# A change to a kernel

A Trainium2 kernel in raw Bass. Each change is traced through the code before it is run; then its result is given, and at the end why.

## The inputs

The reference program's inputs, by name, type and shape:

~~~text
x: float32 [16, 512, 64]
adj: float32 [16, 512, 512]
L1_gnn_W: float32 [64, 64]
L2_gnn_weight: float32 [4, 1, 64, 64]
L2_gnn_bias: float32 [1, 1, 64]
L3_gnn_weight: float32 [64, 64]
L3_gnn_bias: float32 [64]
~~~

## The kernel

This version passes the check below.

~~~python
import concourse.bass as bass
from concourse import mybir
from contextlib import ExitStack
F32 = mybir.dt.float32
F32R = mybir.dt.float32r
BF16 = mybir.dt.bfloat16
ALU = mybir.AluOpType
ACT = mybir.ActivationFunctionType
AX = mybir.AxisListType
SLOTS = 4
EPS = 1e-5
MEAN, LINEAR, CHEB0, XT, CHEB1, CHEB2, CONV = STAGES = range(7)
NORMS = (MEAN, LINEAR, CHEB2, CONV)
PARTS = (MEAN, CHEB0, CHEB1, CHEB2)
FEEDS = {MEAN: LINEAR, LINEAR: CHEB0, CHEB0: CHEB1, CHEB1: CHEB2, CHEB2: CONV}
PASS = [(LINEAR, g) for g in range(SLOTS)] \
    + [(CHEB0, 0), (CHEB0, 1), (XT, 0), (CHEB0, 2), (XT, 1), (CHEB0, 3), (XT, 2), (XT, 3)] \
    + [(CHEB1, g) for g in range(SLOTS)] + [(CHEB2, g) for g in range(SLOTS)] \
    + [(CONV, 0), (CONV, 1), (CONV, 2), (MEAN, 0), (CONV, 3), (MEAN, 1), (MEAN, 2), (MEAN, 3)]
LAST_PASS = [step for step in PASS if step[0] != MEAN]
JOB_STEPS = [step for step in PASS if step[0] in (LINEAR, CHEB0, CHEB1, CONV)]
FIRST_STEPS = [(CONV, 0), (CONV, 1), (CONV, 2), (MEAN, 0)]
HANDED = [step for step in PASS if step[0] not in (XT, MEAN)] + [step for step in PASS if step[0] == MEAN]
SUM_STEPS = [step for step in PASS if step[0] in (LINEAR, CHEB0, CHEB1, CHEB2)]
def resnorm_kernel(nc, x, adj, w1, w2, b2, w3, b3, out):
    graphs, nodes, feat = x.shape
    P = 128
    tiles = nodes // P
    jobs = SLOTS * tiles
    groups = graphs // SLOTS
    wide = 2 * feat
    assert wide == P and graphs % SLOTS == 0
    a_view = adj.rearrange("b (t p) m -> b p t m", p=P)
    x_view = x.rearrange("b (t p) f -> b p t f", p=P)
    out_view = out.rearrange("b (t p) f -> b p t f", p=P)
    ctx = ExitStack()
    with ctx:
        def sb(name, shape, dt=F32):
            return ctx.enter_context(nc.sbuf_tensor(name, shape, dt))
        def sem(name):
            return ctx.enter_context(nc.semaphore(name))
        a_rows = [sb(f"a_rows{g}", [P, tiles, nodes]) for g in range(SLOTS)]
        at_hi = sb("at_hi", [P, 2, SLOTS, tiles, nodes], F32R)
        at_lo = sb("at_lo", [P, 2, SLOTS, tiles, nodes], F32R)
        centred = [sb(f"centred{g}", [P, tiles, feat]) for g in range(SLOTS)]
        xf = [sb(f"xf{g}", [P, tiles, feat]) for g in range(SLOTS)]
        xb = [sb(f"xb{g}", [P, tiles, feat]) for g in range(SLOTS)]
        x_over_d = [sb(f"x_over_d{g}", [P, tiles, feat]) for g in range(SLOTS)]
        dx = [sb(f"dx{g}", [P, tiles, feat]) for g in range(SLOTS)]
        operand = [sb(f"operand{g}", [P, tiles, wide], F32R) for g in range(SLOTS)]
        y = [sb(f"y{g}", [P, tiles, feat]) for g in range(SLOTS)]
        part = sb("part", [P, tiles, feat])
        hi_plus_lo = sb("hi_plus_lo", [P, tiles, feat])
        square = sb("square", [P, tiles, feat + 1])
        pt_sb = [sb(f"pt_sb{r}", [P, nodes]) for r in range(2)]
        summed = sb("summed", [P, nodes], BF16)
        cols = SLOTS * tiles
        rowsum = sb("rowsum", [P, cols])
        clipped = sb("clipped", [P, cols])
        inv_deg = sb("inv_deg", [P, cols])
        inv_sum = sb("inv_sum", [P, cols])
        d = sb("d", [P, cols])
        inv_d = sb("inv_d", [P, cols])
        feat_sum = sb("feat_sum", [P, cols])
        var_eps = sb("var_eps", [P, cols])
        rstd = sb("rstd", [P, cols])
        minus_half = sb("minus_half", [P, cols])
        ident = sb("ident", [P, P])
        fold_m = {s: sb(f"fold_m{s}", [P, wide]) for s in FEEDS.values()}
        fold_v0 = sb("fold_v0", [P, wide])
        w1_rows = sb("w1_rows", [feat, wide])
        w2_sb = sb("w2_sb", [P, 4, feat])
        b2_sb = sb("b2_sb", [P, 1, feat])
        b3_sb = sb("b3_sb", [P, 1, feat])
        w_sum = sb("w_sum", [P, 8])
        w_tmp = sb("w_tmp", [P, 2, feat])
        pt = [ctx.enter_context(nc.psum_tensor(f"pt{r}", [P, nodes], F32)) for r in range(2)]
        turned = [ctx.enter_context(nc.psum_tensor(f"turned{r}", [P, nodes], F32)) for r in range(2)]
        folded_banks = [ctx.enter_context(nc.psum_tensor(f"folded{g}", [P, nodes], F32))
                        for g in range(SLOTS)]
        folded = [bank[:, :].rearrange("p (t c) -> p t c", c=wide) for bank in folded_banks]
        first_banks = (turned[0], turned[1], folded_banks[2], folded_banks[3])
        a_loaded = [sem(f"a_loaded{g}") for g in range(SLOTS)]
        x_loaded = [sem(f"x_loaded{g}") for g in range(SLOTS)]
        xf_free = [sem(f"xf_free{g}") for g in range(SLOTS)]
        weights_loaded = sem("weights_loaded")
        turned_done = sem("turned_done")
        product_done = sem("product_done")
        fold_done = sem("fold_done")
        w1_turned = sem("w1_turned")
        at_hi_done = sem("at_hi_done")
        rows_summed = sem("rows_summed")
        pt_copied = sem("pt_copied")
        squared = sem("squared")
        hi_done = sem("hi_done")
        at_lo_done = sem("at_lo_done")
        feat_summed = sem("feat_summed")
        centred_done = sem("centred_done")
        halves_added = sem("halves_added")
        part_done = sem("part_done")
        y_done = sem("y_done")
        cheb_done = sem("cheb_done")
        variance_done = sem("variance_done")
        norm_done = sem("norm_done")
        dx_done = sem("dx_done")
        lo_done = sem("lo_done")
        clip_done = sem("clip_done")
        stats_done = sem("stats_done")
        w1_copied = sem("w1_copied")
        eyes_done = sem("eyes_done")
        setup_done = sem("setup_done")
        ident_started = sem("ident_started")
        ident_done = sem("ident_done")
        rstd_done = sem("rstd_done")
        biased_done = sem("biased_done")
        over_d_done = sem("over_d_done")
        d_done = sem("d_done")
        inv_d_done = sem("inv_d_done")
        def is_first_mean(i, s):
            return s == MEAN and isinstance(i, int) and i == 0
        def pass_of(i, s):
            at = i - 1 if s == MEAN else i
            return at, LAST_PASS if isinstance(at, int) and at == groups - 1 else PASS
        def count_in_order(i, s, g, stages):
            if is_first_mean(i, s):
                return g + 1
            at, order = pass_of(i, s)
            index = [step for step in order if step[0] in stages].index((s, g))
            return at * sum(step[0] in stages for step in PASS) + SLOTS + index + 1
        def step_count(i, s, g):
            return count_in_order(i, s, g, STAGES)
        def bank_of(i, s, g):
            return g % 2 if is_first_mean(i, s) else pass_of(i, s)[1].index((s, g)) % 2
        def norm_count(i, s, g):
            return count_in_order(i, s, g, NORMS)
        def part_count(i, s, g):
            return count_in_order(i, s, g, PARTS)
        def handed_count(i, s, g):
            if is_first_mean(i, s):
                return SLOTS + g + 1
            return pass_of(i, s)[0] * len(HANDED) + 2 * SLOTS + HANDED.index((s, g)) + 1
        def operand_count(i, s, g):
            if is_first_mean(i, s):
                return g + 1
            source = {LINEAR: MEAN, CHEB0: LINEAR, CHEB1: CHEB0, CHEB2: CHEB1, CONV: CHEB2, MEAN: CONV}[s]
            return handed_count(i - 1 if s == MEAN else i, source, g)
        def cheb_count(i, s, g):
            return i * (2 * SLOTS) + (s == CHEB1) * SLOTS + g + 1
        def biased_count(i, s, g):
            return i * (2 * SLOTS) + (s == CHEB2) * SLOTS + g + 1
        def slot_count(i, g):
            return i * SLOTS + g + 1
        def job_count(i, job):
            return i * jobs + job + 1
        def cols_of(t, g):
            return t[:, g * tiles:(g + 1) * tiles]
        def by_row(t, g):
            return cols_of(t, g).unsqueeze(2).broadcast_to([P, tiles, feat])
        def steps_of(i, last_group):
            return [(i + 1 if s == MEAN else i, s, g) for s, g in (LAST_PASS if last_group else PASS)]
        def job_at(s, g, last_group, carriers=JOB_STEPS):
            if last_group or (s, g) not in carriers:
                return None
            return carriers.index((s, g))
        EYES = (CHEB0, CHEB1, CHEB2)
        SETUP_STEPS = 19
        block = ctx.enter_context(nc.Block())
        @block.sync
        def _(sp):
            def load_a(p, g):
                sp.dma_start(a_rows[g][:, :, :], a_view[p * SLOTS + g]).then_inc(a_loaded[g], 16)
            def load_x(p, g):
                sp.dma_start(centred[g][:, :, :], x_view[p * SLOTS + g]).then_inc(x_loaded[g], 16)
            def reload_a(p, slots=range(SLOTS)):
                for g in slots:
                    sp.wait_ge(turned_done, job_count(p - 1, g * tiles + tiles - 1))
                    sp.wait_ge(rows_summed, job_count(p - 1, g * tiles + tiles - 1))
                    load_a(p, g)
            def reload_x(p):
                sp.wait_ge(y_done, norm_count(p - 1, MEAN, SLOTS - 1))
                for g in range(SLOTS):
                    load_x(p, g)
            def store(i, slots=range(SLOTS)):
                for g in slots:
                    sp.wait_ge(norm_done, norm_count(i, CONV, g))
                    sp.dma_start(out_view[i * SLOTS + g], xf[g][:, :, :]).then_inc(xf_free[g], 16)
            sp.dma_start(w1_rows[:, 0:feat], w1).then_inc(weights_loaded, 16)
            sp.dma_start(w1_rows[:, feat:wide], w1).then_inc(weights_loaded, 16)
            for half in (0, feat):
                sp.dma_start(w2_sb[half:half + feat, :, :],
                              w2.rearrange("k o c d -> c (k o) d")).then_inc(weights_loaded, 16)
                sp.dma_start(fold_m[CONV][half:half + feat, 0:feat], w3).then_inc(weights_loaded, 16)
            sp.dma_start(b2_sb[:, 0, :], b2[0, 0, :].partition_broadcast(P)).then_inc(weights_loaded, 16)
            sp.dma_start(b3_sb[:, 0, :], b3.partition_broadcast(P)).then_inc(weights_loaded, 16)
            for g in range(SLOTS):
                load_x(0, g)
                load_a(0, g)
            reload_a(1)
            with sp.Fori(0, groups - 2) as i:
                reload_x(i + 1)
                reload_a(i + 2, range(SLOTS - 1))
                store(i, range(SLOTS - 1))
                reload_a(i + 2, (SLOTS - 1,))
                store(i, (SLOTS - 1,))
            reload_x(groups - 1)
            store(groups - 2)
            store(groups - 1)
            for g in range(SLOTS):
                sp.wait_ge(xf_free[g], 16 * groups + 16)
        @block.tensor
        def _(pe):
            def turn(p, job, banks=turned):
                g, c = job // tiles, job % tiles
                bank = banks[job % len(banks)]
                if c == 0:
                    pe.wait_ge(a_loaded[g], 16 * p + 16)
                if not isinstance(p, int) or job >= len(banks):
                    pe.wait_ge(at_lo_done, job_count(p, job) - len(banks))
                for t in range(tiles):
                    last = nc.tensor.transpose(bank[:, t * P:(t + 1) * P],
                                               a_rows[g][:, t, c * P:(c + 1) * P], ident[:, :])
                last.then_inc(turned_done, 1)
            def product(i, s, g):
                r = bank_of(i, s, g)
                if not isinstance(i, int) or s != MEAN or g >= 2:
                    pe.wait_ge(pt_copied, step_count(i, s, g) - 2)
                if s == XT:
                    pe.wait_ge(over_d_done, slot_count(i, g))
                    for u in range(tiles // 2):
                        last = nc.tensor.transpose(pt[r][:, u * P:(u + 1) * P],
                                                   x_over_d[g][:, 2 * u:2 * u + 2, :], ident[:, :])
                    last.then_inc(product_done, 1)
                    return
                if s == MEAN:
                    pe.wait_ge(at_lo_done, job_count(i, g * tiles + tiles - 1))
                pe.wait_ge(lo_done, operand_count(i, s, g))
                for c in range(tiles):
                    for a in (at_hi, at_lo):
                        last = nc.tensor.matmul(pt[r][:, :], operand[g][:, c, :], a[:, i % 2, g, c, :],
                                                start=(c == 0 and a is at_hi),
                                                stop=(c == tiles - 1 and a is at_lo))
                last.then_inc(product_done, 1)
            def fold(i, s, g):
                r = bank_of(i, s, g)
                pe.wait_ge(pt_copied, step_count(i, s, g))
                if (s, g) == (LINEAR, 0):
                    pe.wait_ge(setup_done, SETUP_STEPS)
                    pe.wait_ge(eyes_done, len(EYES))
                if s == XT:
                    pe.wait_ge(part_done, part_count(i, CHEB0, g))
                    for u in range(tiles // 2):
                        last = nc.tensor.matmul(folded[g][:, 2 * u:2 * u + 2, feat:wide],
                                                pt_sb[r][:, u * P:(u + 1) * P], fold_v0[:, :],
                                                start=False, stop=False, skip_group_check=True)
                    last.then_inc(fold_done, 1)
                    return
                if s == MEAN and not is_first_mean(i, s):
                    pe.wait_ge(y_done, norm_count(i - 1, CONV, g))
                for t in range(tiles):
                    if s == MEAN:
                        last = nc.tensor.transpose(folded[g][:, t, :], pt_sb[r][:, t * P:(t + 1) * P],
                                                   ident[:, :])
                        continue
                    last = nc.tensor.matmul(folded[g][:, t, :], pt_sb[r][:, t * P:(t + 1) * P],
                                            fold_m[s][:, :],
                                            start=(t == 0 and s not in (CHEB1, CHEB2)),
                                            stop=(t == tiles - 1), skip_group_check=True)
                last.then_inc(fold_done, 1)
            def turn_slot(g):
                for c in range(tiles):
                    turn(0, g * tiles + c, first_banks)
            pe.wait_ge(ident_done, 1)
            pe.wait_ge(weights_loaded, 16 * 8)
            nc.tensor.transpose(pt[1][:, 0:feat], w1_rows[:, :], ident[0:feat, 0:feat]).then_inc(w1_turned, 1)
            turn_slot(0)
            turn_slot(1)
            product(0, MEAN, 0)
            fold(0, MEAN, 0)
            turn_slot(2)
            pe.wait_ge(w1_copied, 1)
            product(0, MEAN, 1)
            fold(0, MEAN, 1)
            turn_slot(3)
            product(0, MEAN, 2)
            product(0, MEAN, 3)
            fold(0, MEAN, 2)
            def group(i, last_group):
                before = (i, MEAN, SLOTS - 1)
                for step in steps_of(i, last_group):
                    product(*step)
                    job = job_at(*step[1:], last_group)
                    if job is not None:
                        turn(i + 1, job)
                    fold(*before)
                    before = step
                if last_group:
                    fold(*before)
            with pe.Fori(0, groups - 1) as i:
                group(i, False)
            group(groups - 1, True)
        @block.scalar
        def _(act):
            def turned_hi(p, job, banks=turned):
                g, c = job // tiles, job % tiles
                act.wait_ge(turned_done, job_count(p, job))
                nc.scalar.activation(at_hi[:, p % 2, g, c, :], banks[job % len(banks)][:, :],
                                     ACT.Copy).then_inc(at_hi_done, 1)
            def sum_rows(p, job):
                g, t = job // tiles, job % tiles
                if t == 0:
                    act.wait_ge(a_loaded[g], 16 * p + 16)
                if g == 0 and t == 0 and not isinstance(p, int):
                    act.wait_ge(stats_done, p * SLOTS)
                    act.wait_ge(inv_d_done, p * SLOTS)
                if not (isinstance(p, int) and p == 0 and job == 0):
                    act.wait_ge(rows_summed, job_count(p, job) - 1)
                nc.scalar.activation(summed[:, :], a_rows[g][:, t, :], ACT.Copy,
                                     accum_out=rowsum[:, job:job + 1]).then_inc(rows_summed, 1)
            def copy_pt(i, s, g):
                r = bank_of(i, s, g)
                act.wait_ge(product_done, step_count(i, s, g))
                if not isinstance(i, int) or s != MEAN or g >= 2:
                    act.wait_ge(fold_done, step_count(i, s, g) - 2)
                n = nodes if s != XT else tiles // 2 * P
                nc.scalar.activation(pt_sb[r][:, 0:n], pt[r][:, 0:n], ACT.Copy).then_inc(pt_copied, 1)
            def square_y(i, s, g):
                act.wait_ge(y_done, norm_count(i, s, g))
                nc.scalar.activation(square[:, :, 0:feat], y[g][:, :, :], ACT.Square,
                                     scale=feat ** -0.5).then_inc(squared, 1)
            def hi_first(p, g):
                act.wait_ge(centred_done, slot_count(p, g))
                if not isinstance(p, int):
                    act.wait_ge(product_done, step_count(p - 1, CONV, g))
                nc.scalar.activation(operand[g][:, :, 0:feat], centred[g][:, :, :],
                                     ACT.Copy).then_inc(hi_done, 1)
            def hi(i, s, g):
                if s == LINEAR:
                    act.wait_ge(dx_done, slot_count(i, g))
                    src = dx[g]
                elif s in (CHEB0, CHEB1):
                    act.wait_ge(cheb_done, cheb_count(i, s, g))
                    src = xf[g]
                else:
                    act.wait_ge(norm_done, norm_count(i, s, g))
                    src = xf[g]
                act.wait_ge(product_done, step_count(i, s, g))
                nc.scalar.activation(operand[g][:, :, 0:feat], src[:, :, :], ACT.Copy).then_inc(hi_done, 1)
            def hi_slot(g):
                hi_first(0, g)
                for c in range(tiles):
                    turned_hi(0, g * tiles + c, first_banks)
            def sum_slot(g, rows=range(tiles)):
                for t in rows:
                    sum_rows(0, g * tiles + t)
            hi_slot(0)
            sum_slot(0)
            hi_slot(1)
            copy_pt(0, MEAN, 0)
            sum_slot(1)
            hi_slot(2)
            square_y(0, MEAN, 0)
            copy_pt(0, MEAN, 1)
            sum_slot(2, (0, 1))
            hi_slot(3)
            hi(0, MEAN, 0)
            sum_slot(2, (2, 3))
            copy_pt(0, MEAN, 2)
            square_y(0, MEAN, 1)
            sum_slot(3, (0, 1))
            copy_pt(0, MEAN, 3)
            hi(0, MEAN, 1)
            sum_slot(3, (2, 3))
            square_y(0, MEAN, 2)
            def group(i, last_group):
                steps_now = steps_of(i, last_group)
                def incoming(n):
                    copy_pt(*steps_now[n])
                    job = job_at(*steps_now[n][1:], last_group)
                    if job is not None:
                        turned_hi(i + 1, job)
                incoming(0)
                hi(i, MEAN, SLOTS - 2)
                square_y(i, MEAN, SLOTS - 1)
                incoming(1)
                before = (i, MEAN, SLOTS - 1)
                for n, step in enumerate(steps_now if last_group else steps_now[:-1]):
                    _, s, g = step
                    if s in NORMS and s not in PARTS:
                        square_y(*step)
                    if before[1] in FEEDS:
                        hi(*before)
                    slot = job_at(s, g, last_group, FIRST_STEPS)
                    if slot is not None:
                        hi_first(i + 1, slot)
                    if s in NORMS and s in PARTS:
                        square_y(*step)
                    if n + 2 < len(steps_now):
                        incoming(n + 2)
                    job = job_at(s, g, last_group, SUM_STEPS)
                    if job is not None:
                        sum_rows(i + 1, job)
                    before = step
            with act.Fori(0, groups - 1) as i:
                group(i, False)
            group(groups - 1, True)
        @block.vector
        def _(dve):
            count = [0]
            def setup(ins):
                count[0] += 1
                ins.then_inc(setup_done, 1)
                dve.wait_ge(setup_done, count[0])
            def sum_feat(p, g):
                dve.wait_ge(x_loaded[g], 16 * p + 16)
                nc.vector.tensor_reduce(cols_of(feat_sum, g), centred[g][:, :, :], AX.X, ALU.add)\
                    .then_inc(feat_summed, 1)
            def centre(p, g):
                dve.wait_ge(feat_summed, slot_count(p, g))
                nc.vector.scalar_tensor_tensor(centred[g][:, :, :], by_row(feat_sum, g), -1.0 / feat,
                                               centred[g][:, :, :], ALU.mult, ALU.add)\
                    .then_inc(centred_done, 1)
            def lo_first(p, g):
                dve.wait_ge(hi_done, operand_count(p, MEAN, g))
                nc.vector.tensor_tensor(operand[g][:, :, feat:wide], centred[g][:, :, :],
                                        operand[g][:, :, 0:feat].bitcast(F32), ALU.subtract)\
                    .then_inc(lo_done, 1)
            def turned_lo(p, job, banks=turned):
                g, c = job // tiles, job % tiles
                dve.wait_ge(at_hi_done, job_count(p, job))
                nc.vector.tensor_tensor(at_lo[:, p % 2, g, c, :], banks[job % len(banks)][:, :],
                                        at_hi[:, p % 2, g, c, :].bitcast(F32), ALU.subtract)\
                    .then_inc(at_lo_done, 1)
            def invert(p, slots):
                first, last = slots[0], slots[-1]
                own = slice(first * tiles, (last + 1) * tiles)
                dve.wait_ge(rows_summed, job_count(p, last * tiles + tiles - 1))
                nc.vector.tensor_scalar(clipped[:, own], rowsum[:, own], 1.0, None, ALU.max)\
                    .then_inc(clip_done, len(slots))
                nc.vector.reciprocal(inv_sum[:, own], rowsum[:, own])
                dve.wait_ge(clip_done, slot_count(p, last))
                nc.vector.reciprocal(inv_deg[:, own], clipped[:, own]).then_inc(stats_done, len(slots))
            def scale_fold(i, s, g):
                if s == MEAN and g > 0:
                    dve.wait_ge(y_done, norm_count(i, MEAN, g - 1))
                elif s in (CHEB0, CHEB1, CHEB2) and (s, g) != (CHEB0, 0):
                    of, slot = (s, g - 1) if g > 0 else (s - 1 if s == CHEB2 else CHEB0, SLOTS - 1)
                    if of == CHEB2:
                        dve.wait_ge(y_done, norm_count(i, of, slot))
                    else:
                        dve.wait_ge(cheb_done, cheb_count(i, of, slot))
                dve.wait_ge(fold_done, step_count(i, s, g))
                if s == MEAN:
                    nc.vector.tensor_reduce(hi_plus_lo[:, :, :],
                                            folded[g].rearrange("p t (h f) -> p t f h", h=2), AX.X,
                                            ALU.add).then_inc(halves_added, 1)
                elif s in (CHEB0, CHEB1):
                    factor = -1.0 if s == CHEB0 else -2.0
                    nc.vector.scalar_tensor_tensor(part[:, :, :], folded[g][:, :, 0:feat], factor,
                                                   by_row(inv_sum, g), ALU.mult, ALU.mult)\
                        .then_inc(part_done, 1)
                elif s == CHEB2:
                    nc.vector.scalar_tensor_tensor(part[:, :, :], folded[g][:, :, feat:wide], -1.0,
                                                   by_row(d, g), ALU.mult, ALU.mult).then_inc(part_done, 1)
            def add_residual(i, s, g):
                if s == MEAN:
                    dve.wait_ge(halves_added, slot_count(i, g))
                    dve.wait_ge(stats_done, slot_count(i, g))
                    nc.vector.tensor_tensor(part[:, :, :], hi_plus_lo[:, :, :], by_row(inv_deg, g),
                                            ALU.mult).then_inc(part_done, 1)
                if s in PARTS:
                    dve.wait_ge(part_done, part_count(i, s, g))
                if s in (CHEB0, CHEB1):
                    if s == CHEB0:
                        dve.wait_ge(biased_done, biased_count(i, LINEAR, g))
                        dve.wait_ge(over_d_done, slot_count(i, g))
                    nc.vector.tensor_tensor(xf[g][:, :, :], part[:, :, :], dx[g][:, :, :], ALU.add)\
                        .then_inc(cheb_done, 1)
                    return
                if s == CONV:
                    dve.wait_ge(biased_done, biased_count(i, CHEB2, g))
                own = part[:, :, :] if s in PARTS else folded[g][:, :, 0:feat]
                residual = {MEAN: centred, LINEAR: xf, CHEB2: xb, CONV: xb}[s][g]
                nc.vector.tensor_tensor(y[g][:, :, :], own, residual[:, :, :], ALU.add)\
                    .then_inc(y_done, 1)
            def read_fold(i, s, g):
                scale_fold(i, s, g)
                add_residual(i, s, g)
            def sum_squares(i, s, g):
                dve.wait_ge(squared, norm_count(i, s, g))
                nc.vector.tensor_reduce(cols_of(var_eps, g), square[:, :, :], AX.X, ALU.add)\
                    .then_inc(variance_done, 1)
            def normalise(i, s, g):
                dve.wait_ge(rstd_done, norm_count(i, s, g))
                if s == MEAN:
                    dve.wait_ge(xf_free[g], 16 * i + 16)
                nc.vector.tensor_tensor(xf[g][:, :, :], y[g][:, :, :], by_row(rstd, g), ALU.mult)\
                    .then_inc(norm_done, 1)
                if s == LINEAR:
                    dve.wait_ge(norm_done, norm_count(i, s, g))
                    dve.wait_ge(d_done, slot_count(i, g))
                    nc.vector.tensor_tensor(dx[g][:, :, :], xf[g][:, :, :], by_row(d, g), ALU.mult)\
                        .then_inc(dx_done, 1)
            def lo(i, s, g):
                dve.wait_ge(hi_done, handed_count(i, s, g))
                src = dx[g] if s == LINEAR else xf[g]
                nc.vector.tensor_tensor(operand[g][:, :, feat:wide], src[:, :, :],
                                        operand[g][:, :, 0:feat].bitcast(F32), ALU.subtract)\
                    .then_inc(lo_done, 1)
            for g in range(SLOTS):
                nc.vector.memset(xf[g][:, 0, 0:1], 0.0).then_inc(xf_free[g], 16)
            setup(nc.vector.memset(minus_half[:, :], -0.5))
            setup(nc.vector.memset(square[:, :, feat:feat + 1], EPS))
            for s in (LINEAR, CONV):
                setup(nc.vector.memset(fold_m[s][:, feat:wide], 0.0))
            setup(nc.vector.memset(fold_v0[:, :], 0.0))
            dve.wait_ge(ident_done, 1)
            for s in EYES:
                nc.vector.tensor_tensor(fold_m[s][:, 0:feat], ident[:, 0:feat], ident[:, feat:wide],
                                        ALU.add).then_inc(eyes_done, 1)
            sum_feat(0, 0)
            centre(0, 0)
            dve.wait_ge(weights_loaded, 16 * 8)
            w1_t = fold_m[LINEAR][:, 0:feat]
            dve.wait_ge(w1_turned, 1)
            nc.vector.tensor_copy(w1_t, pt[1][:, 0:feat]).then_inc(w1_copied, 1)
            dve.wait_ge(w1_copied, 1)
            w3_c = fold_m[CONV][:, 0:feat]
            nc.vector.tensor_reduce(w_sum[:, 0:4], w2_sb[:, :, :], AX.X, ALU.add)
            nc.vector.tensor_reduce(w_sum[:, 4:5], w1_t, AX.X, ALU.add)
            nc.vector.tensor_reduce(w_sum[:, 5:6], w3_c, AX.X, ALU.add)
            nc.vector.tensor_reduce(w_sum[:, 6:7], b2_sb[:, 0, :], AX.X, ALU.add)
            setup(nc.vector.tensor_reduce(w_sum[:, 7:8], b3_sb[:, 0, :], AX.X, ALU.add))
            setup(nc.vector.scalar_tensor_tensor(w2_sb[:, :, :], w_sum[:, 0:4].unsqueeze(2).broadcast_to([P, 4, feat]),
                                                 -1.0 / feat, w2_sb[:, :, :], ALU.mult, ALU.add))
            for n, w in enumerate((w1_t, w3_c, b2_sb[:, 0, :], b3_sb[:, 0, :])):
                setup(nc.vector.scalar_tensor_tensor(w, w_sum[:, 4 + n:5 + n].broadcast_to([P, feat]),
                                                     -1.0 / feat, w, ALU.mult, ALU.add))
            w_k = [w2_sb[:, k, :] for k in range(4)]
            v1, v2, v3 = (fold_m[s][:, feat:wide] for s in (CHEB0, CHEB1, CHEB2))
            setup(nc.vector.tensor_scalar(v3, w_k[3], 2.0, None, ALU.mult))
            setup(nc.vector.scalar_tensor_tensor(v2, w_k[3], 2.0, w_k[2], ALU.mult, ALU.add))
            setup(nc.vector.tensor_scalar(v2, v2, 2.0, None, ALU.mult))
            setup(nc.vector.scalar_tensor_tensor(w_tmp[:, 0, :], w_k[3], 3.0, w_k[1], ALU.mult, ALU.add))
            setup(nc.vector.scalar_tensor_tensor(v1, w_k[2], 2.0, w_tmp[:, 0, :], ALU.mult, ALU.add))
            setup(nc.vector.tensor_tensor(w_tmp[:, 0, :], w_k[0], w_k[1], ALU.add))
            setup(nc.vector.tensor_tensor(w_tmp[:, 1, :], w_k[2], w_k[3], ALU.add))
            for h in range(2):
                rows = slice(h * feat, (h + 1) * feat)
                ins = nc.vector.scalar_tensor_tensor(fold_v0[rows, rows], w_tmp[rows, 0, :], -1.0,
                                                     w_tmp[rows, 1, :], ALU.mult, ALU.subtract)
            setup(ins)
            assert count[0] == SETUP_STEPS, count[0]
            def split_first(g, columns=range(tiles)):
                for c in columns:
                    turned_lo(0, g * tiles + c, first_banks)
            lo_first(0, 0)
            split_first(0)
            sum_feat(0, 1)
            centre(0, 1)
            invert(0, (0,))
            lo_first(0, 1)
            split_first(1)
            sum_feat(0, 2)
            centre(0, 2)
            read_fold(0, MEAN, 0)
            lo_first(0, 2)
            split_first(2)
            sum_feat(0, 3)
            centre(0, 3)
            sum_squares(0, MEAN, 0)
            invert(0, (1,))
            lo_first(0, 3)
            split_first(3, (0, 1))
            normalise(0, MEAN, 0)
            split_first(3, (2, 3))
            lo(0, MEAN, 0)
            read_fold(0, MEAN, 1)
            invert(0, (2,))
            sum_squares(0, MEAN, 1)
            read_fold(0, MEAN, 2)
            normalise(0, MEAN, 1)
            lo(0, MEAN, 1)
            sum_squares(0, MEAN, 2)
            invert(0, (3,))
            read_fold(0, MEAN, 3)
            normalise(0, MEAN, 2)
            sum_squares(0, MEAN, 3)
            lo(0, MEAN, 2)
            def group(i, last_group):
                steps_now = steps_of(i, last_group)
                def split_job(n):
                    if n < len(steps_now):
                        job = job_at(*steps_now[n][1:], last_group)
                        if job is not None:
                            turned_lo(i + 1, job)
                split_job(0)
                before = (i, MEAN, SLOTS - 1)
                for n, step in enumerate(steps_now):
                    _, s, g = step
                    if s in PARTS:
                        scale_fold(*step)
                        if before[1] in NORMS:
                            normalise(*before)
                        add_residual(*step)
                    else:
                        if s != XT:
                            read_fold(*step)
                        if before[1] in NORMS:
                            normalise(*before)
                    if s in NORMS and s not in PARTS:
                        sum_squares(*step)
                    if before[1] in FEEDS:
                        lo(*before)
                    slot = job_at(s, g, last_group, FIRST_STEPS)
                    if slot is not None:
                        lo_first(i + 1, slot)
                    if s in NORMS and s in PARTS:
                        sum_squares(*step)
                    split_job(n + 1)
                    if s == XT and not last_group:
                        sum_feat(i + 1, g)
                        centre(i + 1, g)
                    if (s, g) == (CONV, 1) and not last_group:
                        invert(i + 1, range(SLOTS))
                    before = step
                if last_group:
                    normalise(*before)
            with dve.Fori(0, groups - 1) as i:
                group(i, False)
            group(groups - 1, True)
        @block.gpsimd
        def _(pool):
            nc.gpsimd.memset(ident[:, :], 0.0).then_inc(ident_started, 1)
            pool.wait_ge(ident_started, 1)
            nc.gpsimd.affine_select(out=ident[:, :], in_=ident[:, :], compare_op=ALU.not_equal, fill=1.0,
                                    base=0, pattern=[[-1, P]], channel_multiplier=1).then_inc(ident_done, 1)
            def root(p, g):
                pool.wait_ge(rows_summed, job_count(p, g * tiles + tiles - 1))
                if not isinstance(p, int):
                    pool.wait_ge(part_done, part_count(p - 1, CHEB2, g))
                nc.gpsimd.tensor_tensor(cols_of(d, g), cols_of(rowsum, g), cols_of(minus_half, g),
                                        ALU.pow).then_inc(d_done, 1)
                pool.wait_ge(d_done, slot_count(p, g))
                nc.gpsimd.tensor_tensor(cols_of(inv_d, g), cols_of(rowsum, g), cols_of(d, g),
                                        ALU.mult).then_inc(inv_d_done, 1)
            def root_var(i, s, g):
                pool.wait_ge(variance_done, norm_count(i, s, g))
                nc.gpsimd.tensor_tensor(cols_of(rstd, g), cols_of(var_eps, g), cols_of(minus_half, g),
                                        ALU.pow).then_inc(rstd_done, 1)
            def add_bias(i, s, g):
                bias = b2_sb if s == LINEAR else b3_sb
                if (s, g) == (LINEAR, 0):
                    pool.wait_ge(setup_done, SETUP_STEPS)
                pool.wait_ge(norm_done, norm_count(i, s, g))
                nc.gpsimd.tensor_tensor(xb[g][:, :, :], xf[g][:, :, :], bias[:, :, :].broadcast_to([P, tiles, feat]),
                                        ALU.add).then_inc(biased_done, 1)
            def over_d(i, g):
                pool.wait_ge(norm_done, norm_count(i, LINEAR, g))
                pool.wait_ge(inv_d_done, slot_count(i, g))
                nc.gpsimd.tensor_tensor(x_over_d[g][:, :, :], xf[g][:, :, :], by_row(inv_d, g), ALU.mult)\
                    .then_inc(over_d_done, 1)
            pool.wait_ge(setup_done, 2)
            root(0, 0)
            root(0, 1)
            root_var(0, MEAN, 0)
            root(0, 2)
            root_var(0, MEAN, 1)
            root_var(0, MEAN, 2)
            root_var(0, MEAN, 3)
            root(0, 3)
            def group(i, last_group):
                before = (i, MEAN, SLOTS - 1)
                for step in steps_of(i, last_group):
                    _, s, g = step
                    if before[1] == LINEAR:
                        over_d(i, before[2])
                    if before[1] in (LINEAR, CHEB2):
                        add_bias(*before)
                    if s in NORMS:
                        root_var(*step)
                    if s == CONV and not last_group:
                        root(i + 1, g)
                    before = step
            with pool.Fori(0, groups - 1) as i:
                group(i, False)
            group(groups - 1, True)
_INS = ['x', 'adj', 'L1_gnn_W', 'L2_gnn_weight', 'L2_gnn_bias', 'L3_gnn_weight', 'L3_gnn_bias']
_OUTS = [((16, 512, 64), 'float32')]
def kernel(**inputs):
    import numpy as _np
    import concourse.bacc as _bacc
    from concourse import mybir as _mybir
    from concourse.bass_utils import run_bass_kernel_spmd as _run
    nc = _bacc.Bacc("TRN2", target_bir_lowering=False, num_devices=1)
    arrays, args = {}, []
    for name in _INS:
        a = _np.ascontiguousarray(inputs[name])
        arrays[f"in_{name}_dram"] = a
        args.append(nc.dram_tensor(f"in_{name}_dram", a.shape, _mybir.dt.from_np(a.dtype), kind="ExternalInput").ap())
    for i, (shape, dtype) in enumerate(_OUTS):
        dt = _mybir.dt.from_np(_np.dtype(dtype))
        args.append(nc.dram_tensor(f"out_{i}_dram", shape, dt, kind="ExternalOutput").ap())
    resnorm_kernel(nc, *args)
    r = _run(nc, [arrays], core_ids=[0])
    got = tuple(r.results[0][f"out_{i}_dram"] for i in range(len(_OUTS)))
    return got[0]
~~~

## The check

Each version is built for the chip and then run in the instruction-level simulator with its race detector on. The run must end, and the outputs must be finite and agree with the reference within bounds. A version can fail by a data race, a semaphore race, a deadlock, NaN or inf, wrong values, a read of memory that it has not written, or a refusal by the build. The simulator fills memory that was never written with NaN and refuses most reads of bytes that still belong to an earlier tile.

## Change 1, to the kernel above

~~~diff
--- before.py
+++ after.py
@@ -9,18 +9,24 @@
 AX = mybir.AxisListType
 SLOTS = 4
 EPS = 1e-5
-MEAN, LINEAR, CHEB0, XT, CHEB1, CHEB2, CONV = STAGES = range(7)
+MEAN, LINEAR, CHEB0, XT, CHEB1, CHEB2, CONV = range(7)
+STAGES = (MEAN, LINEAR, CHEB0, XT, CHEB1, CHEB2, CONV)
 NORMS = (MEAN, LINEAR, CHEB2, CONV)
 PARTS = (MEAN, CHEB0, CHEB1, CHEB2)
 FEEDS = {MEAN: LINEAR, LINEAR: CHEB0, CHEB0: CHEB1, CHEB1: CHEB2, CHEB2: CONV}
 PASS = [(LINEAR, g) for g in range(SLOTS)] \
     + [(CHEB0, 0), (CHEB0, 1), (XT, 0), (CHEB0, 2), (XT, 1), (CHEB0, 3), (XT, 2), (XT, 3)] \
     + [(CHEB1, g) for g in range(SLOTS)] + [(CHEB2, g) for g in range(SLOTS)] \
-    + [(CONV, 0), (CONV, 1), (CONV, 2), (MEAN, 0), (CONV, 3), (MEAN, 1), (MEAN, 2), (MEAN, 3)]
+    + [(CONV, 0), (CONV, 1), (MEAN, 0), (CONV, 2), (MEAN, 1), (CONV, 3), (MEAN, 2), (MEAN, 3)]
 LAST_PASS = [step for step in PASS if step[0] != MEAN]
 JOB_STEPS = [step for step in PASS if step[0] in (LINEAR, CHEB0, CHEB1, CONV)]
-FIRST_STEPS = [(CONV, 0), (CONV, 1), (CONV, 2), (MEAN, 0)]
-HANDED = [step for step in PASS if step[0] not in (XT, MEAN)] + [step for step in PASS if step[0] == MEAN]
+FIRST_STEPS = [(CHEB2, 3), (CONV, 0), (MEAN, 0), (MEAN, 1)]
+FIRST = 7
+HANDED = []
+for before, step in zip(PASS[-1:] + PASS[:-1], PASS):
+    HANDED += [before] if before[0] in FEEDS else []
+    HANDED += [(FIRST, FIRST_STEPS.index(step))] if step in FIRST_STEPS else []
+HANDED = HANDED[1:] + HANDED[:1]
 SUM_STEPS = [step for step in PASS if step[0] in (LINEAR, CHEB0, CHEB1, CHEB2)]
 def resnorm_kernel(nc, x, adj, w1, w2, b2, w3, b3, out):
     graphs, nodes, feat = x.shape
@@ -138,12 +144,16 @@
         def handed_count(i, s, g):
             if is_first_mean(i, s):
                 return SLOTS + g + 1
-            return pass_of(i, s)[0] * len(HANDED) + 2 * SLOTS + HANDED.index((s, g)) + 1
+            at, order = pass_of(i, s)
+            handed = HANDED if order is PASS else [source for source in HANDED if source in LAST_PASS]
+            return at * len(HANDED) + 2 * SLOTS + handed.index((s, g)) + 1
         def operand_count(i, s, g):
-            if is_first_mean(i, s):
-                return g + 1
-            source = {LINEAR: MEAN, CHEB0: LINEAR, CHEB1: CHEB0, CHEB2: CHEB1, CONV: CHEB2, MEAN: CONV}[s]
-            return handed_count(i - 1 if s == MEAN else i, source, g)
+            if s == MEAN:
+                return g + 1 if is_first_mean(i, s) else handed_count(i - 1, FIRST, g)
+            source = {LINEAR: MEAN, CHEB0: LINEAR, CHEB1: CHEB0, CHEB2: CHEB1, CONV: CHEB2}[s]
+            if s == LINEAR and HANDED.index((MEAN, g)) < HANDED.index((FIRST, SLOTS - 1)):
+                return handed_count(i, MEAN, g) + (HANDED.index((FIRST, SLOTS - 1)) - HANDED.index((MEAN, g)))
+            return handed_count(i, source, g)
         def cheb_count(i, s, g):
             return i * (2 * SLOTS) + (s == CHEB1) * SLOTS + g + 1
         def biased_count(i, s, g):
@@ -462,6 +472,8 @@
                     nc.vector.scalar_tensor_tensor(part[:, :, :], folded[g][:, :, feat:wide], -1.0,
                                                    by_row(d, g), ALU.mult, ALU.mult).then_inc(part_done, 1)
             def add_residual(i, s, g):
+                if s in (LINEAR, CONV):
+                    dve.wait_ge(fold_done, step_count(i, s, g))
                 if s == MEAN:
                     dve.wait_ge(halves_added, slot_count(i, g))
                     dve.wait_ge(stats_done, slot_count(i, g))
@@ -482,9 +494,6 @@
                 residual = {MEAN: centred, LINEAR: xf, CHEB2: xb, CONV: xb}[s][g]
                 nc.vector.tensor_tensor(y[g][:, :, :], own, residual[:, :, :], ALU.add)\
                     .then_inc(y_done, 1)
-            def read_fold(i, s, g):
-                scale_fold(i, s, g)
-                add_residual(i, s, g)
             def sum_squares(i, s, g):
                 dve.wait_ge(squared, norm_count(i, s, g))
                 nc.vector.tensor_reduce(cols_of(var_eps, g), square[:, :, :], AX.X, ALU.add)\
@@ -562,7 +571,8 @@
             split_first(1)
             sum_feat(0, 2)
             centre(0, 2)
-            read_fold(0, MEAN, 0)
+            scale_fold(0, MEAN, 0)
+            add_residual(0, MEAN, 0)
             lo_first(0, 2)
             split_first(2)
             sum_feat(0, 3)
@@ -574,15 +584,18 @@
             normalise(0, MEAN, 0)
             split_first(3, (2, 3))
             lo(0, MEAN, 0)
-            read_fold(0, MEAN, 1)
+            scale_fold(0, MEAN, 1)
+            add_residual(0, MEAN, 1)
             invert(0, (2,))
             sum_squares(0, MEAN, 1)
-            read_fold(0, MEAN, 2)
+            scale_fold(0, MEAN, 2)
+            add_residual(0, MEAN, 2)
             normalise(0, MEAN, 1)
             lo(0, MEAN, 1)
             sum_squares(0, MEAN, 2)
             invert(0, (3,))
-            read_fold(0, MEAN, 3)
+            scale_fold(0, MEAN, 3)
+            add_residual(0, MEAN, 3)
             normalise(0, MEAN, 2)
             sum_squares(0, MEAN, 3)
             lo(0, MEAN, 2)
@@ -597,26 +610,31 @@
                 before = (i, MEAN, SLOTS - 1)
                 for n, step in enumerate(steps_now):
                     _, s, g = step
-                    if s in PARTS:
+                    reads_ahead = n + 1 < len(steps_now) and steps_now[n + 1][1] == MEAN
+                    if s in (CHEB0, CHEB1, CHEB2):
                         scale_fold(*step)
                         if before[1] in NORMS:
                             normalise(*before)
                         add_residual(*step)
                     else:
                         if s != XT:
-                            read_fold(*step)
+                            add_residual(*step)
                         if before[1] in NORMS:
                             normalise(*before)
-                    if s in NORMS and s not in PARTS:
+                    if s in (LINEAR, CONV):
                         sum_squares(*step)
+                    if reads_ahead and s == MEAN:
+                        scale_fold(*steps_now[n + 1])
                     if before[1] in FEEDS:
                         lo(*before)
                     slot = job_at(s, g, last_group, FIRST_STEPS)
                     if slot is not None:
                         lo_first(i + 1, slot)
-                    if s in NORMS and s in PARTS:
+                    if s in (CHEB2, MEAN):
                         sum_squares(*step)
                     split_job(n + 1)
+                    if reads_ahead and s != MEAN:
+                        scale_fold(*steps_now[n + 1])
                     if s == XT and not last_group:
                         sum_feat(i + 1, g)
                         centre(i + 1, g)
~~~

### Trace

1. Hunks in order.
 - Constants: `STAGES` becomes an explicit tuple. `PASS` tail becomes CONV0, CONV1, MEAN0, CONV2, MEAN1, CONV3, MEAN2, MEAN3. `FIRST_STEPS` becomes (CHEB2,3), (CONV,0), (MEAN,0), (MEAN,1). `HANDED` is rebuilt with FIRST = 7 entries.
 - `handed_count`, `operand_count`: values awaited on `hi_done` and `lo_done`.
 - `add_residual`: a `fold_done` wait for LINEAR and CONV. `read_fold` is deleted and its prologue calls expanded.
 - Vector `group`: the MEAN `scale_fold` (writes `hi_plus_lo`, reads `folded[g]`) moves one step earlier.

2. HANDED by hand. PASS indices: 0-3 LINEAR; 4 C0.0, 5 C0.1, 6 XT0, 7 C0.2, 8 XT1, 9 C0.3, 10 XT2, 11 XT3; 12-15 CHEB1; 16-19 CHEB2; 20 CONV0, 21 CONV1, 22 MEAN0, 23 CONV2, 24 MEAN1, 25 CONV3, 26 MEAN2, 27 MEAN3.
 The loop appends `before` (if in FEEDS), then FIRST, per step: M3, L0-L3 (steps 1-4), C0.0 (5), C0.1 (6), C0.2 (8), C0.3 (10), C1.0-3 (13-16), C2.0, C2.1, C2.2 (17-19), F0 at step 19, C2.3 at 20 then F1, step 22 gives only F2 (before is CONV1), step 23 gives M0, step 24 gives F3 (before is CONV2), step 25 M1, step 26 none, step 27 M2.
 Rotated: L0..L3, C0 x4, C1 x4, C2.0-2, F0, C2.3, F1, F2, M0, F3, M1, M2, M3. That is 24 entries, matching the old length 6x4.

3. Emission order against HANDED. Scalar `group` does `hi(before)`, then `hi_first` for the slot. Steps run over `steps_now[:-1]`, indices 0-26, with an opening `hi(i, MEAN, 2)` before the loop and (MEAN,3) as `before` at n=0.
 Step 27 is skipped, so M2 is issued at the next trip's opening: M2, then M3. Order: ..., M1 (25), M2, M3. It agrees.
 Vector runs all 28 steps, with `lo(before)` where `before` is in FEEDS: M2 at step 27, M3 at next n=0. It agrees.

4. Offset. Prologue `hi_done`: hi_first 0-3 and hi MEAN 0,1, so 6; the opening adds M2 (7) and M3 (8) of pass 0. Then L0 of pass 0 is 9 = 0*24+8+1. For the MEAN of pass 1, `pass_of` gives at=0; M0 index 19 gives 28.
 In the last pass, `handed` filters to L, C0, C1, C2 (16 entries), dropping F0: C2.3 gets index 15, matching a last pass that issues no FIRST.
 `pass_of(i, FIRST)` for i a symbolic register returns PASS; `handed_count(i-1, FIRST, g)` as PE calls `product(i+1, MEAN, g)` yields at=i. For the last group, MEAN is not a step, so it is not called. For `lo_first(p=i+1)`, `operand_count(i+1, MEAN, g)` gives the FIRST count of trip i. Consistent.
 `is_first_mean(i, FIRST)` is false, as needed.

5. Does `operand_count` for LINEAR need a correction? M0 (19) precedes F3 (20): the wait becomes M0 + 1, stricter. At runtime trip 0, at = i-1 = -1 gives -24+8+19+1+1 = 5, while the real M0 count in the prologue is 5.
 Let that be checked: `lo_first` 0-3 give 4, lo M0 5, M1 6, M2 7, M3 8. Formula M0 = -24+8+19+1 = 4, plus HANDED(F3)-HANDED(M0) = 1, giving 5. The others: M1 index 21 gives 6, M2 7, M3 8. The correction exists for precisely this.
 But `hi_done` for M0 is awaited through `handed_count` directly in `lo`: `lo(0, MEAN, 0)` uses the static form, 5. In the loop M0 of trip i is waited on as `lo(i+1, MEAN, 0)` with at=i, value 28 + 24i. Correct for the real order.
 For trip i>0, the LINEAR wait of M0+1 is F3's lo, issued before M1. Reached. In the last group `operand_count(groups-1, LINEAR, 0)` is also M0+1 with at=groups-2, already issued.

6. PE order: can the earlier MEANs deadlock? `fold(MEAN0)` comes after product(CONV2), turn, and waits `y_done` CONV0. `norm_count` uses the PASS index, NORMS order: L0-3, C2.0-3, CONV0, CONV1, M0, CONV2, M1, CONV3, M2, M3. Vector emits y in `add_residual` in step order, so the count fits.
 `product(MEAN0)` at step 22 waits `at_lo_done` of job 3 of pass i+1 and FIRST 0's lo. FIRST 0 lo is at vector step 19; fine. MEAN1 at 24 needs F1 (vector step 20). MEAN2 at 26 needs F2 (vector step 22). MEAN3 at 27 needs F3 (vector step 24).
 JOB_STEPS: L 0-3, C0 4-7, C1 8-11, CONV0..3 12-15. MEAN2 needs job 11. MEAN3 needs job 15, carried at step 25, whose `split_job` runs at vector n=24. Before product 27 PE needs folds up to step 25, with vector step 24 needing folded MEAN1 only. Fine.

7. Vector's read-ahead. At step 21 (CONV1), end: `scale_fold(MEAN0)` waits `fold_done` of step 22. PE `fold(22)` follows product(23) and turn job 14. product(23)=CONV2 waits lo of C2.2, issued at vector step 19; `pt_copied` of step 21.
 turn job 14 waits `at_lo_done` for job 12, split at n=19. fold(22) waits `y_done` CONV0 (vector step 20) and copy_pt(22), which scalar runs as incoming(22) at its n=20, after square_y(CONV0), hi(C2.3), hi_first(1).
 Copying step 23 is not required for fold 22. Scalar's incoming(21) includes turned_hi job 13, needing turn 13 after product 21: available.
 `split_job(n+1)` at vector n=21 is for step 22, no job. So vector at 21's end waits fold 22, with nothing it owes still pending. PE product(23) needs bank 1: `pt_copied` for step 21. Satisfied.

8. Step 22 on vector: `add_residual(MEAN0)` waits `halves_added`, `stats_done`. `stats_done` for pass i+1 comes from `invert` at (CONV,1), still after the read-ahead within step 21. It waits `rows_summed` for job 15, carried by SUM_STEPS, ending at CHEB2 3. Fine.
 Then normalise(CONV1) waits rstd; `sum_squares(CONV1)` was in step 21. Pool root_var(CONV1) follows root(i+1,0), which waits `part_done` of C2.0. Fine.
 reads_ahead at 22? Step 23 is CONV2, false. F2 `lo_first` waits hi F2, issued by scalar n=22 before square_y(MEAN0). Scalar hi_first(F2): `product_done` CONV2 step 23, for slot 2. PE product(23) came before fold(22). Good. sum_squares(MEAN0) waits scalar square_y, after `y_done`. Good.

9. hi_first waits generally: F0 at scalar n=19 waits `product_done` of CONV0, step 20. PE product(20) is after fold(18), before fold(19). product(20) waits lo of C2.0 (vector n=17) and `pt_copied` step 18. Reached without scalar's n=19.
 F1 at n=20 waits product 21, which needs lo C2.1 (vector n=18). F3 at n=24 waits product(25) CONV3, needing lo C2.3 at vector n=20 and `pt_copied` of step 23. Good.
 Vector n=19: lo C2.2, then lo_first(F0) waits scalar's F0. Vector has done add_residual(C2.3), needing fold 19, which follows product 20 and turn 12. Scalar F0 requires nothing later. Then sum_squares(C2.3) waits square after hi_first. Order hi_first, square_y matches.

10. Step 23 vector: add_residual(CONV2), fold 23 after product 24; normalise(MEAN0), sum_squares(CONV2), lo(M0). Scalar n=23: square_y(CONV2), hi(M0), incoming(25). Then `split_job(24)`, then scale_fold(MEAN1), waiting fold 24 after product 25 and turn 15; fold 24 waits `y_done` CONV1.
 turn 15 waits job 13 lo. product 25 waits pt_copied 23. copy_pt(24) is scalar n=22. All earlier.
 But job 14 (step 23) is split at n=22, fine. Step 24: add_residual(M1), normalise(CONV2), lo_first(F3), sum_squares(M1), split_job(25): job 15, scalar turned_hi at n=23. Step 25: CONV3, normalise(M1), sum_squares, lo(M1), read-ahead MEAN2: fold 26 after product 27.
 product 27 needs lo F3 (vector n=24), at_lo job 15 (n=24), pt_copied 25. copy_pt(26) at scalar n=24. Good. In scalar n=25: square_y(CONV3), hi(M1), incoming(27).
 Step 26: add_residual(M2), normalise(CONV3), then read-ahead `scale_fold(MEAN3)` since s == MEAN. It waits fold 27, which PE issues in the next trip, after product(L0)!

11. Can that wait be met? MEAN3 read-ahead at vector step 26 waits `fold_done` of step 27. fold(27) is PE next-trip `fold(*before)` after product(i+1, L0) and turn(job 0). product(L0) waits lo of M0 plus 1, meaning value of M0+1, and M0 lo was n=23. `pt_copied` of step 26 is done. Lo counter: awaited is F3's, n=24. No M1/M2 need.
 turn(i+2, 0) needs `a_loaded` from sync and `at_lo_done` job count -2 = job 14 of the prior pass. Sync's reload_a(i+2, 0..2) waits reload_x(i+1), which waits `y_done` for MEAN 3 of trip i-prior: norm_count(i, MEAN, 3), produced at the end of the preceding trip, or prologue.
 So sync issues reload_a(i+2, slot 0) during trip i, needing turned_done job 3 and rows_summed. It completes. fold(27) itself also needs copy_pt(27): scalar n=25, and `y_done` CONV3: vector 25. Loops have separate engine trips; no barrier in the printed kernel's Fori. If Fori had an all-engine barrier, the passing code's fold at the trip boundary does not settle it; raw Fori runs on each engine's own stream.
 At the last loop trip, the product(L0) of the last group is without turn. Fine.

12. Does read-ahead MEAN3 overwrite `hi_plus_lo` too early? scale_fold(M3) waits `y_done` MEAN 2, issued at step 26's add_residual; M2's reading of `hi_plus_lo` was before. For M1: waits `y_done` MEAN0. M0: `g > 0` guards, so none: prior reader is the previous trip's M3, followed by many same-queue waits, such as part_done of M3. Closed.
 `part` in add_residual(MEAN): previous `part` reader is the preceding MEAN's y, covered by that `y_done`; for M0, previous part reader is y of C2.3. `y_done` of CHEB2 3 was waited on? Formerly (CONV steps between) `squared` of C2.3 in sum_squares, following scalar's `y_done` wait. Closed.

13. Next trip, vector n=0 at step L0: before loop split_job(0), which waits at_hi job 0: scalar's incoming(0) is its opening line, no dependence on vector beyond turn. Then hi(MEAN 2) waits norm M2. Vector's step 27: add_residual(M3), normalise(M2), lo(M2), which waits scalar's next-trip hi M2, after incoming(0): needs turn job 0, PE after product L0. Closed.
 hi waits product MEAN2, done. sum_squares(M3) at step 27 waits square_y(M3), scalar next trip after hi M2. Order matches. incoming(0) copy_pt(L0) waits fold_done minus 2, step 26. Done.
 copy_pt then incoming(1): product(L1) needs lo of M1 (n=25). good; turn job 1 needs at_lo job 15. Good.

14. LINEAR: add_residual(L0) now waits fold itself, formerly through scale_fold. LINEAR's removed scale_fold had only the fold wait. CONV likewise; biased wait remains. Pool add_bias(C2.3) at step 20 before root. Counts `biased_count` untouched. Pool root_var order is unchanged per step; pool `root(i+1,1)` rewrites `d` and `inv_d`: `part_done` C2.g closes d, and over_d, which reads `inv_d`, is earlier on pool than the `d_done` increment that root waits for before it writes `inv_d`.
 d is waited by `part_count(p-1, CHEB2, g)`. part order: M's in step order; read-ahead changes `halves_added` only. Closed.

15. `rstd`, `var_eps` columns: variance(M0) after normalise(CONV0)? normalise(CONV0) at step 21, sum_squares(M0) step 22; pool's root_var(M0) waits variance. Slot 0 rstd read by normalise(CONV0) on vector at 21 before variance M0; the race would need completion of that read. sum_squares(M0) waits squared(M0), through scalar's y wait on add_residual after; `y[0]` too: add_residual(M0) writes y[0] while normalise(CONV0) reads it, with vector work between. A completion chain: add_residual(M0) waits `part_done`/`halves_added`, later vector completions. Before, CONV0's normalise was at 21 and M0's own step at 23. Vector queues are strict FIFO, and halves_added follows normalise(CONV0) in queue; completed later instruction implies the reads ended. Slot 3: normalise(CONV3) at 26 precedes scale_fold(M3), then M3 at 27. halves_added of M3 comes after it. Closed.
 Slots 1 and 2: normalise(CONV1) at step 22, M1 at 24; normalise(CONV2) at 24, M2 at 26. Fine.

16. xf[g] in normalise(MEAN g) waits `xf_free` = 16*(i+1)+16 with store(i,g). Sync store order: slots 0-2, reload_a(i+2, 3), store 3. Store of slot 0 waits reload_a(i+2, range(3)): turned jobs through 11 (C1.3) and rows. Store 3 waits turned job 15 (CONV3), turn after product 25. normalise(M3) is next trip. Normalise(M0) at 23 needs store 0. Closed. Store 2 norm CONV2 at 24, M2 normalise at 27. Fine.

17. `centred` early F0: hi_first(0) at step 19 needs centre(i+1, 0) at XT0. Operand[0] write by hi_first waits product CONV0. lo_first writes operand half: after hi. The M residual reads centred; sum_feat next. reload_x waits y M3. Closed. PSUM: fold(MEAN g) waits `y_done` CONV g, and CONV g fold then reader; LINEAR fold after MEAN read: PE fold(L0) writes folded[0], M0 halves were read before norm/lo M0, whose lo is waited: operand wait for L0 is M0 count +1. Closed.

18. Unused-name check: `before, step` module loop variables shadow nothing harmful; `read_fold` has no caller left, since prologue and group are both expanded. Prologue `scale_fold(0, MEAN, 0)` retains all waits. bank parity: last pass unaffected; M0 at 22 uses bank 0, CONV2 23 bank 1. Last-pass CONV waits on `LAST_PASS` index in step_count and part counts unchanged; `steps_now[n+1]` never MEAN there.

19. Weighing: every recount fits issue order, and trip 0's M0 offset is handled. The riskiest access is the read-ahead of MEAN3, `scale_fold(*steps_now[n + 1])` at step 26, across PE's trip boundary; it closes through `product` L0 needing only F3's lo. Forecast: passes.

Verdict before the run: it passes the check (chance of passing: 80 in 100).

### Result

The version passed the check.

## Why change 1 passed

A near version deadlocked:

~~~text
DeadlockException: Deadlock detected!
simulate(): machine quiescent with 45 timeline(s) still parked — deadlock:
  core 0 I-1641: parked on SemWait { wait: SyncWait { sync_type: semaphore, id: 132, ant_name: Some("lo_done"), wait_mode: sem_ge_imm, wait_value: Some(97), wait_reg: None }, receive_overhead_ns: 29 }
  core 0 I-228: parked on SemWait { wait: SyncWait { sync_type: semaphore, id: 130, ant_name: Some("norm_done"), wait_mode: sem_ge_imm, wait_value: Some(61), wait_reg: None }, receive_overhead_ns: 0 }
[cut]
~~~

From that version to this one:

~~~diff
--- before.py
+++ after.py
@@ -145,5 +145,7 @@
             if is_first_mean(i, s):
                 return SLOTS + g + 1
-            return pass_of(i, s)[0] * len(HANDED) + 2 * SLOTS + HANDED.index((s, g)) + 1
+            at, order = pass_of(i, s)
+            handed = HANDED if order is PASS else [source for source in HANDED if source in LAST_PASS]
+            return at * len(HANDED) + 2 * SLOTS + handed.index((s, g)) + 1
         def operand_count(i, s, g):
             if s == MEAN:
~~~

The easiest place to break is the last group's count. `HANDED` now lists hand-offs in issue order, so `(FIRST, 0)` stands at index 15 and `(CHEB2, 3)` at 16. The last group issues no `hi_first` or `lo_first`, because `job_at` returns `None` there, so its `(CHEB2, 3)` is only the sixteenth hand-off of the pass.

With 16 graphs there are 4 groups, and the final totals of `hi_done` and `lo_done` can be at most 3*24 + 8 + 16 = 96. The near version indexed the full list: 72 + 8 + 16 + 1 = 97, the value parked on in the message. The first wait is `product` of `(CONV, 3)` on the tensor engine: only `product` waits on `lo_done`, and only this call asks for 97. By the code, `lo` of `(CHEB2, 3)` also waits for `hi_done` 97, so the vector engine stops before `normalise` of `(CONV, 0)`. That leaves the last `store` short of `norm_done` 48 + 4 + 8 + 1 = 61, the message's second wait.

`handed = HANDED if order is PASS else [source for source in HANDED if source in LAST_PASS]` removes the FIRST and MEAN entries, giving index 15 and a wait of 96. In the kernel before the change `(CHEB2, 3)` already had index 15, as the entries for the next group came after it.

The rule comes from the code and the message: a wait must not exceed the increments issued.

The trace in hindsight. The forecast was right. Step 4 decided it: it filtered the last pass to 16 entries and gave `(CHEB2, 3)` index 15, which yields 96, where the near version waited for 97 and parked. Steps 2, 3 and 5 recount correctly, including the 24 entries and the trip-0 value of 5.

One clause of step 11 is false: it says that the passing code does not settle whether `Fori` has a barrier between engines. In the kernel before the change, the vector engine's last step of a trip already calls `scale_fold` of `(MEAN, 3)`, which waits for a `fold` that the tensor engine issues only in its next trip, so a barrier there would have deadlocked that kernel too. The step's conclusion holds. Step 15 inferred finished reads from queue order. The pass bears out both conclusions for the simulator; the chip was not run.

To carry over. When next-group hand-offs are moved ahead of a current-group hand-off in a counted order, recount the waits of the last group, which skips them, and compare the largest with the total increments issued.
